# Batched multi-head graph attention with residual, normalisation and guarded general fallback

A Trainium2 kernel in raw Bass, and a series of changes to it. Each change is traced through the code, then its result is given.

For each batch, `fast_pass` runs eight units, one per head and half of the nodes: VectorE and ScalarE compare scores, VectorE masks them with the adjacency, TensorE sums them into `acc`, and GpSimd combines, scales and adds the residual. While a batch runs, the next one is prepared: its `x` chunks and first five `adj` chunks are loaded into `xs` and `stage`, turned by TensorE through the two halves of `tp`, and taken by VectorE. The order of `tp` uses is fixed by `TP_AT`, and `tp_full` and `tp_free` count those uses, so a wait value names one use of one bank. The sync queue moves score rows through the DRAM tensor `rows_d`, and the GpSimd queue loads eight `adj` chunks per batch, each raising `adj_in[i]` by 16. Guards collected on the way set `flag`, and `general_pass` recomputes when it is not zero.

## The inputs

The reference program's inputs, by name, type and shape:

~~~text
x: float32 [8, 2048, 256]
adj: int32 [8, 2048, 2048]
L0_gnn_W: float32 [4, 256, 64]
L0_gnn_a_src: float32 [4, 5, 64]
L0_gnn_a_dst: float32 [4, 5, 64]
L0_gnn_bias: float32 [4, 64]
L0_gnn_ln_gamma: float32 [4, 64]
L0_gnn_ln_beta: float32 [4, 64]
~~~

## The kernel

This version passes the check below. Parts that the changes do not touch are left out, as marked.

~~~python
import numpy as np
from contextlib import ExitStack
import concourse.bass as bass
from concourse import mybir
F32 = mybir.dt.float32
F16 = mybir.dt.float16
BF16 = mybir.dt.bfloat16
F8 = mybir.dt.float8e4
I8 = mybir.dt.int8
U32 = mybir.dt.uint32
I32 = mybir.dt.int32
ALU = mybir.AluOpType
ACT = mybir.ActivationFunctionType
AX = mybir.AxisListType
P = 128
EDGE4 = 0x20202020
NOT_ONE4 = 0xFEFEFEFE
BIG = 2.0 ** 100
QUANTUM = 1.5 * 2.0 ** -40
SCALE = 4096.0
TINY = 2.0 ** -90
SLOPE = 0.01
EPS_HEAD = 1e-6
EPS_OUT = 1e-5
NEG = -1e9
SPAN_LIMIT = 11.0
LOW_LIMIT = 60.0
SIZE_LIMIT = 1e6
H_LIMIT = 15.9
DVE_QUARTERS = (0, 1)
DVE_STEPS = 79
POOL_STEPS = 84
UNIT_STEPS = 28
OUT_STEPS = 4
class Steps:
    def __init__(self, sem):
        self.sem, self.base, self.n = sem, 0, 0
    def rebase(self, base):
        self.base, self.n = base, 0
# ... lines 40 to 47 left out
def wait(eng, sem, value):
    if isinstance(value, int) and value <= 0:
        return
    eng.wait_ge(sem, value)
def adj_resnorm(nc, *tensors):
    with nc.sbuf_tensor("flag", [1, 1], I32) as flag:
        fast_pass(nc, flag, *tensors)
        general_pass(nc, flag, *tensors)
def fast_pass(nc, flag, x, adj, w, a_src, a_dst, bias, gamma, beta, out):
    NB, N, D = x.shape
    H, _, HO = w.shape
    assert (N, D, H, HO) == (2048, 256, 4, 64)
    KB = D // P
    Q = N // 512
    TILES = N // P
    HALF = N // 2
    UNITS = 2 * H
    HT = HALF // P
    E1 = HO + 1
    EX = HO + 2
    WE = H * EX
    ctx = ExitStack()
    with ctx:
        def sb(name, shape, dt):
            return ctx.enter_context(nc.sbuf_tensor(name, shape, dt))
        def psum(name, shape):
            return ctx.enter_context(nc.psum_tensor(name, shape, F32))
        def sem(name):
            return ctx.enter_context(nc.semaphore(name))
# ... lines 77 to 101 left out
        rowf = [sb(f"rowf{i}", [P, H, TILES], F32) for i in range(2)]
        pm = sb("pm", [P, 16], F32)
        mx = sb("mx", [16, 1], F32)
        mmb = sb("mmb", [P, 16], F32)
# ... lines 106 to 128 left out
        rows_d = nc.dram_tensor("score_rows", [NB, 2 * H, N], F32).ap()
        mx_d = nc.dram_tensor("score_bounds", [NB, 16], F32).ap()
# ... lines 131 to 153 left out
        dd_done = sem("dd_done")
        exp_done = sem("exp_done")
        bx_done = sem("bx_done")
        d_done = sem("d_done")
        xtot_done = sem("xtot_done")
        x_prep = sem("x_prep")
        fin1 = sem("fin1")
        fin2 = sem("fin2")
        var1 = sem("var1")
        std1 = sem("std1")
        ln1 = sem("ln1")
        res = sem("res")
        var2 = sem("var2")
        std2 = sem("std2")
        y_done = sem("y_done")
        v_step = sem("v_step")
        p_step = sem("p_step")
        v_cmp = sem("v_cmp")
        hs_done = sem("hs_done")
        scale_done = sem("scale_done")
        settled_at = sem("settled_at")
        flag_in = sem("flag_in")
        flag_sum = sem("flag_sum")
        flag_set = sem("flag_set")
        TP_W, TP_X0, TP_PM0, TP_M0, TP_START, TP_BATCH = 0, 4, 12, 18, 28, 30
        TP_AT = {0: ["m5"], 1: ["m6", "x0"], 2: ["m7", "x1", "x2"], 3: ["x3", "m8"], 4: ["pm", "m9"],
                 5: ["m10"], 6: ["m11"], 7: ["m12"]}
        body_use, at = {}, 0
        for k in range(UNITS):
            for what in TP_AT[k]:
                body_use[what] = at
                at += 6 if what == "pm" else 2
        assert at == TP_BATCH
        def tp_at(b, what, last=False):
            return b * TP_BATCH + (TP_START + body_use[what] - (2 if last and what == "m7" else 0))
        def row_chunk(b, m, s):
            return one(adj, b)[512 * (m // 2):512 * (m // 2) + 512, :].rearrange("(p c) j -> p c j", c=4)[:, 2 * (m % 2) + s, :]
        def one(t, b):
            if isinstance(b, int):
                return t[b]
            return t[bass.ds(b, 1)].rearrange("o n d -> (o n) d")
        def nodes(t, b, q):
            return one(t, b)[512 * q:512 * q + 512, :].rearrange("(p c) d -> p c d", c=4)
        def words(t):
            return t[:].rearrange("p q i c -> p q (i c)").bitcast(U32)
        def loop_batches(eng, steps, per_batch, batch):
            batch(0, 0, True, NB == 1)
            base = steps.base + steps.n if steps else 0
            pairs = (NB - 2) // 2
            assert NB % 2 == 0
# ... lines 204 to 208 left out
                        batch(2 * j + (1 + i), (1 + i) % 2, False, False)
                        assert not steps or steps.n == per_batch, steps.n
                if steps:
                    steps.rebase(base + (NB - 2) * per_batch)
            batch(NB - 1, (NB - 1) % 2, False, True)
        def settled(eng):
            eng.sem_inc(settled_at, 1)
        block = ctx.enter_context(nc.Block())
        @block.sync
        def _(sp):
            def load_x(b, j, last_use):
                wait(sp, tp_full, last_use)
                sp.dma_start(xs[:], nodes(x, b, j)).then_inc(x_in, 16)
            def load_scores(b, k, n):
                half, h = k // H, k % H
                wait(sp, u_done, 4 * (n - 1))
                wait(sp, gl_done, 4 * (n - 1))
                src = one(rows_d, b)[2 * h:2 * h + 1, half * HALF:(half + 1) * HALF]
                sp.dma_start(sB[k % 2][:], src.to_broadcast([P, HALF])).then_inc(sB_in[k % 2], 16)
            def bounds_and_rows(b, nb):
                sp.wait_ge(mx_done, nb + 1)
                dst = one_mx(b)
                sp.dma_start(dst.rearrange("o m -> m o"), mx[:]).then_inc(mx_out, 16)
                sp.wait_ge(mx_out, 16 * nb + 16)
                sp.dma_start(mmb[:], one_mx(b).to_broadcast([P, 16])).then_inc(mx_in, 16)
                for r in range(2):
                    sp.wait_ge(row_done, 2 * nb + r + 1)
                    sp.dma_start(one(rows_d, b)[:, r * HALF:(r + 1) * HALF],
                                 rowb[r].rearrange("p k i -> p (k i)")).then_inc(rows_out, 16)
                sp.wait_ge(rows_out, 32 * nb + 32)
            def one_mx(b):
                return mx_d[b:b + 1] if isinstance(b, int) else mx_d[bass.ds(b, 1)]
            def load_res(b, half, n):
                for g in range(2):
                    wait(sp, y_out, 16 * n)
                    sp.dma_start(xr[:, 4 * g:4 * g + 4, :], nodes(x, b, 2 * half + g)).then_inc(xr_in, 16)
            def store_res(b, half, n):
                sp.wait_ge(y_done, n + 1)
                for g in range(2):
                    sp.dma_start(nodes(out, b, 2 * half + g), xr[:, 4 * g:4 * g + 4, :]).then_inc(y_out, 16)
            for kb in range(KB):
                sp.dma_start(We[:, kb, :, 0:HO], w[:, kb * P:(kb + 1) * P, :].rearrange("h p e -> p h e")
                             ).then_inc(const_in, 16)
            sp.dma_start(aa[0:H, :], a_src[:, 0, :]).then_inc(const_in, 16)
            sp.dma_start(aa[H:2 * H, :], a_dst[:, 0, :]).then_inc(const_in, 16)
            for dst, src in ((gammaB[:], gamma), (betaB[:], beta), (biasB[:].rearrange("p h e -> p (h e)"), bias)):
                sp.dma_start(dst, src.rearrange("(o h) e -> o (h e)", o=1).to_broadcast([P, D])).then_inc(const_in, 16)
            load_x(0, 0, 0)
            for j in range(1, Q):
                load_x(0, j, TP_X0 + 2 * j)
            bounds_and_rows(0, 0)
            load_scores(0, 0, 0)
            load_scores(0, 1, 1)
            def batch(b, par, first, last):
                for k in range(UNITS):
                    n = UNITS * b + k
                    if k == 0 and not first:
                        store_res(b - 1, 0, 2 * b - 2)
                        load_res(b - 1, 1, 4 * b - 2)
                    if k == 3 and not first:
                        store_res(b - 1, 1, 2 * b - 1)
                    if k == 4:
                        load_res(b, 0, 4 * b)
                    if not last and k in (0, 2, 3):
                        for j in {0: (0,), 2: (1, 2), 3: (3,)}[k]:
                            load_x(b + 1, j, tp_at(b, f"x{j - 1}") + 2 if j else (TP_X0 + 8 if first else tp_at(b - 1, "x3") + 2))
                    if not last and k == 4:
                        bounds_and_rows(b + 1, b + 1)
                    if k + 2 < UNITS:
                        load_scores(b, k + 2, n + 2)
                    elif not last:
                        load_scores(b + 1, k + 2 - UNITS, n + 2)
            loop_batches(sp, None, 0, batch)
            store_res(NB - 1, 0, 2 * NB - 2)
            load_res(NB - 1, 1, 4 * NB - 2)
            store_res(NB - 1, 1, 2 * NB - 1)
            sp.wait_ge(y_out, 16 * 4 * NB)
        @block.gpsimd
        def _(pool):
            ps = Steps(p_step)
            def load_adj(b, m, taken):
                for i in range(2):
                    wait(pool, tp_free, taken - 1 + i)
                    pool.dma_start(stage[i][:], row_chunk(b, m, i)).then_inc(adj_in[i], 16)
            def prep_operands(b, par, h, branches=(0, 1)):
                if 0 in branches:
                    pool.wait_ge(bx_done, b + 1)
# ... lines 296 to 317 left out
            def combine(b, par, n, k, g):
                half, h = k // H, k % H
                t0 = half * HT + 4 * g
                if (k, g) == (0, 0):
                    pool.wait_ge(exp_done, 3 * b + 3)
                pool.wait_ge(acc_free, 4 * n + 2 * g + 2)
                a = accS[g][:].rearrange("p t (j s e) -> p t j s e", j=2, s=2)
                hi, lower = a[:, :, :, 0, :], a[:, :, 1, 0, :]
                ps.chain(pool, nc.gpsimd.tensor_tensor(hi, hi, a[:, :, :, 1, :], ALU.add))
                ps.chain(pool, nc.gpsimd.tensor_tensor(
                    lower, lower, rowf[par][:, h, t0:t0 + 4].unsqueeze(2).to_broadcast([P, 4, E1]), ALU.mult))
                nc.gpsimd.tensor_tensor(a[:, :, 0, 0, :], a[:, :, 0, 0, :], lower, ALU.add).then_inc(fin1, 1)
                pool.wait_ge(fin1, 2 * n + g + 1)
            def bc(t):
                return t[:].unsqueeze(1).to_broadcast([P, HT, D])
            def residual_in(n):
                pool.wait_ge(xr_in, 32 * n + 32)
                ps.chain(pool, nc.gpsimd.tensor_tensor(xr[:], xr[:], bc(betaB), ALU.add))
            def residual(par, half, n):
                v = hx[par][:, half * HT:(half + 1) * HT, :, 0:HO]
                g = gammaB[:].rearrange("p (h e) -> p h e", h=H).unsqueeze(1).to_broadcast([P, HT, H, HO])
                pool.wait_ge(ln1, n + 1)
                ps.chain(pool, nc.gpsimd.tensor_tensor(v, v, g, ALU.mult))
                y = xr[:].rearrange("p t (h e) -> p t h e", h=H)
                nc.gpsimd.tensor_tensor(y, y, v, ALU.add).then_inc(res, 1)
                pool.wait_ge(res, n + 1)
            ps.chain(pool, nc.gpsimd.memset(ident[:], 0.0))
            load_adj(0, 0, 0)
            nc.gpsimd.affine_select(out=ident[:], in_=ident[:], compare_op=ALU.not_equal, fill=1.0,
                                    base=0, pattern=[[-1, P]], channel_multiplier=1).then_inc(made, 1)
            for m in range(1, 3):
                load_adj(0, m, TP_M0 + 2 * m)
            pool.wait_ge(const_in, 16 * 7)
            prep_operands(0, 0, 0)
            for m in range(3, 6):
                load_adj(0, m, TP_M0 + 2 * m)
            prep_operands(0, 0, 1)
            prep_operands(0, 0, 2, (0,))
            def batch(b, par, first, last):
                for k in range(UNITS):
                    n = UNITS * b + k
                    if k == 0 and not first:
                        load_adj(b, 5, tp_at(b - 1, "m12") + 2)
                    elif k in (1, 2):
                        load_adj(b, k + 5, tp_at(b, f"m{k + 4}") + 2)
                    elif k > 2 and not last:
                        load_adj(b + 1, k - 3, tp_at(b, f"m{k + 4}") + 2)
                    before = {0: (b, par, 2, (1,)), 1: (b, par, 3, (1,))}.get(k)
                    after = {0: [(b, par, 3, (0,))]}.get(k, [])
                    if k in (6, 7) and not last:
                        before = (b + 1, 1 - par, k - 6, (1 if k == 6 else 0,))
                    if k == 5 and not last:
                        after = [(b + 1, 1 - par, 0, (0,))]
                    if k == 7 and not last:
                        after = [(b + 1, 1 - par, 1, (1,)), (b + 1, 1 - par, 2, (0,))]
                    if k == 0 and not first:
                        combine(b - 1, 1 - par, n - 1, UNITS - 1, 1)
                    elif k > 0:
                        combine(b, par, n - 1, k - 1, 1)
                    if before:
                        prep_operands(*before)
                    combine(b, par, n, k, 0)
                    if k == 1 and not first:
                        residual_in(2 * b - 1)
                        residual(1 - par, 1, 2 * b - 1)
                    if k == 4:
                        residual_in(2 * b)
                    if k == 6:
                        residual(par, 0, 2 * b)
                    for operands in after:
                        prep_operands(*operands)
            loop_batches(pool, ps, POOL_STEPS, batch)
            combine(NB - 1, (NB - 1) % 2, UNITS * NB - 1, UNITS - 1, 1)
            residual_in(2 * NB - 1)
            residual((NB - 1) % 2, 1, 2 * NB - 1)
        @block.scalar
        def _(act):
            def compare(b, k, n, q):
                h = k % H
                if q == 0:
                    act.wait_ge(d_done, b + 1)
                    act.wait_ge(sB_in[k % 2], n_half(b, k) * 16 + 16)
                wait(act, gl_done, 4 * n + q - 1)
                settled(act)
                for c in range(3 if q in DVE_QUARTERS else 4):
                    last = nc.scalar.activation(Us[q % 2][:, :, c], sB[k % 2][:], ACT.Relu,
                                                bias=dpos[:, h, 4 * q + c:4 * q + c + 1], scale=BIG, saturate=False)
# ... lines 405 to 413 left out
            def take_h(b, par, t):
                v = TILES * b + t
                if t % (TILES // 2) == 0:
                    wait(act, res, 2 * b - (3 if t == 0 else 2))
                act.wait_ge(h_full, v + 1)
                nc.scalar.copy(hx[par][:, t, :, :].rearrange("p h e -> p (h e)"), hp[:, t % 2, 0:WE]).then_inc(h_out, 1)
# ... lines 420 to 433 left out
            def stat(which):
                return (vv[:], rs2[:], var2, std2) if which else (lnA[:, 3, :], rs1[:], var1, std1)
            def batch(b, par, first, last):
                for k in range(UNITS):
                    n = UNITS * b + k
                    for q in range(5):
                        if q < 4 and k + 1 < UNITS:
                            compare(b, k + 1, n + 1, q)
                        elif q < 4 and not last:
                            compare(b + 1, 0, n + 1, q)
                        if q > 0:
                            take(n, q - 1)
                        projected = {(2, 1): 0, (2, 3): 1, (3, 1): 2, (4, 1): 3}.get((k, q))
                        if projected is not None and not last:
                            for c in range(4):
                                take_h(b + 1, 1 - par, 4 * projected + c)
                        if q == 2 and not last and k == 5:
                            factors(b + 1, 1 - par)
                    if k in (0, 2) and not first:
                        deviation(2 * b - 1, *stat(k))
                    if k in (4, 7):
                        deviation(2 * b, *stat(k - 4))
# ... lines 456 to 459 left out
        def _(pe):
            def tp_bank(u):
                wait(pe, tp_free, u - 1)
            def turn_x(b, j, u):
                pe.wait_ge(x_in, 16 * (Q * b + j) + 16)
                for kb in range(KB):
                    tp_bank(u + kb)
                    for c in range(4):
                        last = nc.tensor.transpose(tp[:, kb, c * P:(c + 1) * P], xs[:, c, kb * P:(kb + 1) * P], ident[:])
                    last.then_inc(tp_full, 1)
            def project(b, j, u):
                pe.wait_ge(tp_free, u + 2)
                for c in range(4):
                    v = TILES * b + 4 * j + c
                    wait(pe, h_out, v - 1)
                    for kb in range(KB):
                        last = nc.tensor.matmul(hp[:, c % 2, 0:WE], xT[:, kb, c * P:(c + 1) * P],
                                                We[:, kb, :, :].rearrange("p h e -> p (h e)"),
                                                start=(kb == 0), stop=(kb == KB - 1))
                    last.then_inc(h_full, 1)
            def turn_scores(b, u):
                pe.wait_ge(pm_done, b + 1)
                tp_bank(u)
                nc.tensor.transpose(tp[0:16, 0, 0:P], pm[:], ident[:]).then_inc(tp_full, 1)
                pe.wait_ge(sd_done, b + 1)
                for r in range(4):
                    tp_bank(u + 1 + r)
                    for c in range(4):
                        last = nc.tensor.transpose(tp[0:8, (1 + r) % 2, c * P:(c + 1) * P],
                                                   sd[:, 4 * r + c, :, :].rearrange("p h s -> p (h s)"), ident[:])
                    last.then_inc(tp_full, 1)
                pe.wait_ge(xtot_done, b + 1)
                tp_bank(u + 5)
                for kb in range(KB):
                    last = nc.tensor.matmul(tp[:, 1, 0:WE], xtot[:, kb:kb + 1].to_broadcast([P, P]),
                                            We[:, kb, :, :].rearrange("p h e -> p (h e)"),
                                            start=(kb == 0), stop=(kb == KB - 1))
                last.then_inc(tp_full, 1)
            def turn_adj(b, m, u):
                for i in range(2):
                    pe.wait_ge(adj_in[i], 16 * (8 * b + m) + 16)
                    tp_bank(u + i)
                    for q in range(Q):
                        last = nc.tensor.transpose(tp[:, i, q * P:(q + 1) * P],
                                                   stage[i][:, 512 * q:512 * q + 512].bitcast(F32), ident[:])
                    last.then_inc(tp_full, 1)
            def sums(n, k, t):
                h, buf, bank = k % H, k % 2, t % 4
                for q in range(Q):
                    for c in range(4):
                        first = q == 0 and c == 0
                        nc.tensor.matmul(acc[:, bank, 0:2 * E1], Gm[buf][:, q, t * P:(t + 1) * P, c],
                                         Xh[h][:, 4 * q + c, 0:2 * E1], start=first, stop=False, skip_group_check=True)
                        last = nc.tensor.matmul(acc[:, bank, 2 * E1:4 * E1], Lm[buf][:, q, t * P:(t + 1) * P, c],
                                                Xh[h][:, 4 * q + c, 2 * E1:4 * E1], start=False,
                                                stop=(q == Q - 1 and c == 3), skip_group_check=True)
                        if first:
                            nc.tensor.matmul(acc[:, bank, 0:E1], ones[:], hs[:, h, :], start=False, stop=False,
                                             skip_group_check=True)
                return last
            pe.wait_ge(made, 1)
            pe.wait_ge(const_in, 16 * 7)
            for kb in range(KB):
                for h in range(H):
                    last = nc.tensor.transpose(tp[0:HO, kb, h * P:(h + 1) * P], We[:, kb, h, 0:HO], ident[:])
                last.then_inc(tp_full, 1)
            tp_bank(2)
            nc.tensor.transpose(tp[0:HO, 0, 0:8], aa[:], ident[0:8, 0:8]).then_inc(tp_full, 1)
            pe.wait_ge(tp_free, 3)
            tp_bank(3)
            for kb in range(KB):
                for h in range(H):
                    last = nc.tensor.matmul(tp[:, 1, 2 * (H * kb + h):2 * (H * kb + h) + 2], xT[0:HO, kb, h * P:(h + 1) * P],
                                            aT[:, h:h + H + 1:H], start=True, stop=True)
            last.then_inc(tp_full, 1)
            pe.wait_ge(tp_free, 4)
            for j in range(Q):
                turn_x(0, j, TP_X0 + 2 * j)
                project(0, j, TP_X0 + 2 * j)
            turn_scores(0, TP_PM0)
            pe.wait_ge(dset, 1)
            for chunk in range(5):
                turn_adj(0, chunk, TP_M0 + 2 * chunk)
            def batch(b, par, first, last):
                for k in range(UNITS):
                    n = UNITS * b + k
                    def beside(p):
                        chunk = k + 5
                        if chunk < 8 and p == (0 if k == 2 else 2):
                            turn_adj(b, chunk, tp_at(b, f"m{chunk}", last))
                        if not last:
                            turned = {(1, 3): 0, (2, 1): 1, (2, 3): 2, (3, 2): 3}.get((k, p))
                            projected = {(2, 0): 0, (2, 2): 1, (3, 0): 2, (4, 0): 3}.get((k, p))
                            if turned is not None:
                                turn_x(b + 1, turned, tp_at(b, f"x{turned}"))
                            if projected is not None:
                                project(b + 1, projected, tp_at(b, f"x{projected}"))
                        if k == 4 and p == 3 and not last:
                            turn_scores(b + 1, tp_at(b, "pm"))
                        if chunk >= 8 and p == (3 if k in (3, 4) else 2) and not last:
                            turn_adj(b + 1, chunk - 8, tp_at(b, f"m{chunk}"))
                    pe.wait_ge(gl_done, 4 * n + 4)
                    if k < H:
                        pe.wait_ge(x_prep, 4 * b + k + 1)
                    for p in range(HT // 2):
                        wait(pe, acc_free, 4 * n + p - 1)
                        settled(pe)
                        sums(n, k, 2 * p)
                        sums(n, k, 2 * p + 1).then_inc(acc_full, 1)
                        beside(p)
            loop_batches(pe, None, 0, batch)
            pe.wait_ge(flag_in, 1)
            nc.tensor.matmul(tp[0:1, 0, 0:1], guard[:, 0:1], guard[:, 1:2], start=True, stop=True).then_inc(flag_sum, 1)
        @block.vector
        def _(dve):
            vs = Steps(v_step)
            V = nc.vector
            def chain(ins):
                vs.chain(dve, ins)
            def n_half(b, k):
                return (UNITS // 2) * b + k // 2
            def take_x(b, j, u):
                wait(dve, h_full, TILES * b + 4 * j)
                if j == 0:
                    wait(dve, x_prep, H * b)
                for kb in range(KB):
                    dve.wait_ge(tp_full, u + kb + 1)
                    V.tensor_scalar(xT[:, kb, :], tp[:, kb, :], 1.0, None, ALU.mult, ALU.add,
                                    accum_out=xsum[:, kb, j:j + 1]).then_inc(tp_free, 1)
            def scores(b, par):
# ... lines 590 to 593 left out
                view = sd[:].rearrange("p t h s -> p (h s) t")
                V.tensor_reduce(pm[:, 0:8], view, AX.X, ALU.max)
                V.tensor_reduce(pm[:, 8:16], view, AX.X, ALU.min, negate=True).then_inc(pm_done, 1)
                V.tensor_reduce(xtot[:], xsum[:], AX.X, ALU.add).then_inc(xtot_done, 1)
            def feature_guard(par):
                chain(V.tensor_reduce(guard[:, 2:3], hx[par][:, :, :, 0:HO], AX.XYZ, ALU.max, apply_absolute_value=True))
                chain(V.tensor_tensor(viol[:, 3:4], viol[:, 3:4], guard[:, 2:3], ALU.max))
            def bounds(u):
                dve.wait_ge(tp_full, u + 1)
                V.tensor_reduce(mx[:], tp[0:16, 0, 0:P], AX.X, ALU.max).then_inc(tp_free, 1)
                dve.wait_ge(tp_free, u + 1)
                dve.sem_inc(mx_done, 1)
            def rows(b, u):
                wait(dve, h_full, TILES * b + TILES)
                for r in range(4):
                    dve.wait_ge(tp_full, u + 2 + r)
                    V.tensor_copy(rowb[r // 2][:, r % 2, :], tp[0:8, (1 + r) % 2, :]).then_inc(tp_free, 1)
                    if r % 2:
                        dve.wait_ge(tp_free, u + 2 + r)
                        dve.sem_inc(row_done, 1)
            def mean_parts(b, u):
                dve.wait_ge(tp_full, u + 6)
                V.tensor_scalar(hf[:, :, 0:HO], tp[:, 1, 0:WE].rearrange("p (h e) -> p h e", h=H)[:, :, 0:HO], TINY,
                                None, ALU.mult).then_inc(tp_free, 1)
                dve.wait_ge(tp_free, u + 6)
                chain(V.memset(hf[:, :, HO:E1], N * TINY))
                chain(V.tensor_copy(hpart[:, 0], hf[:]))
                chain(V.tensor_tensor(hf[:], hf[:], hpart[:, 0], ALU.subtract))
                chain(V.tensor_copy(hpart[:, 1], hf[:]))
                chain(V.tensor_tensor(hpart[:, 2], hf[:], hpart[:, 1], ALU.subtract))
                wait(dve, x_prep, H * b)
                chain(V.tensor_scalar(hsN[:], hpart[:, 0], ident[:, 0:1], None, ALU.mult))
                chain(V.scalar_tensor_tensor(hsN[:], hpart[:, 1], ident[:, 1:2], hsN[:], ALU.mult, ALU.add))
                V.scalar_tensor_tensor(hsN[:], hpart[:, 2], ident[:, 2:3], hsN[:], ALU.mult, ALU.add
                                       ).then_inc(hs_done, 1)
# ... lines 629 to 642 left out
            def factors_out(b):
                dve.wait_ge(exp_done, 3 * b + 2)
                V.tensor_scalar(Bx[:], Bx[:], SCALE, None, ALU.mult).then_inc(bx_done, 1)
# ... lines 646 to 651 left out
            def take_adj(b, m, u, n_gl):
                half = m // 4
                wait(dve, gl_done, n_gl)
                for i in range(2):
                    dve.wait_ge(adj_in[i], 16 * (8 * b + m) + 16)
                    wait(dve, tp_free, u + i)
                    V.tensor_tensor(seen[:], seen[:], stage[i][:].bitcast(U32), ALU.bitwise_or)
                    at = (2 * (m % 4) + i) * P
                    dve.wait_ge(tp_full, u + i + 1)
                    V.tensor_scalar(Mt[half][:, :, at:at + P], tp[:, i, :].rearrange("p (q i) -> p q i", q=Q).bitcast(U32),
                                    5, EDGE4, ALU.logical_shift_left, ALU.bitwise_and).then_inc(tp_free, 1)
# ... lines 663 to 671 left out
            def masks(k, n, q, tp_done):
                half, buf = k // H, k % 2
                if q == 0:
                    wait(dve, acc_full, 4 * (n - 1))
                    wait(dve, tp_free, tp_done)
                if q in DVE_QUARTERS:
                    dve.wait_ge(v_cmp, len(DVE_QUARTERS) * n + DVE_QUARTERS.index(q) + 1)
                dve.wait_ge(u_done, 4 * n + q + 1)
                u = Us[q % 2][:].rearrange("p i c -> p (i c)").bitcast(U32)
                V.tensor_tensor(words(Gm[buf])[:, q], u, Mt[half][:, q], ALU.bitwise_and)
                V.scalar_tensor_tensor(words(Lm[buf])[:, q], u, 0xFFFFFFFF, Mt[half][:, q], ALU.bitwise_xor,
                                       ALU.bitwise_and).then_inc(gl_done, 1)
            def finish(par, n, k, g):
                half, h = k // H, k % H
                dve.wait_ge(fin1, 2 * n + g + 1)
                chain(V.reciprocal(rdn[:, g, :], accS[g][:, :, HO]))
                num = accS[g][:, :, 0:HO]
                chain(V.tensor_tensor(num, num, rdn[:, g, :].unsqueeze(2).to_broadcast([P, 4, HO]), ALU.mult))
                chain(V.tensor_tensor(num, num, biasB[:, h, :].unsqueeze(1).to_broadcast([P, 4, HO]), ALU.add))
                dst = hx[par][:, half * HT + 4 * g:half * HT + 4 * g + 4, h, 0:HO]
                V.scalar_tensor_tensor(dst, num, 0.0, dst, ALU.max, ALU.add).then_inc(fin2, 1)
# ... lines 693 to 706 left out
            def head_apply(par, half, n):
                v = hx[par][:, half * HT:(half + 1) * HT, :, 0:HO]
                bc = lambda t: t.rearrange("p (t h) -> p t h", h=H).unsqueeze(3).to_broadcast([P, HT, H, HO])
                dve.wait_ge(var1, n + 1)
                chain(V.tensor_tensor(v, v, bc(lnA[:, 4, :]), ALU.subtract))
                dve.wait_ge(std1, n + 1)
                chain(V.reciprocal(rs1[:], rs1[:]))
                V.tensor_tensor(v, v, bc(rs1[:]), ALU.mult).then_inc(ln1, 1)
            def out_stats(n):
                dve.wait_ge(res, n + 1)
                wait(dve, std2, n)
                wait(dve, y_done, n)
                for t in range(HT):
                    last = V.bn_stats(st2[:, t, :], xr[:, t, :])
                chain(last)
                settled(dve)
                for t in range(HT):
                    last = V.bn_aggr(mv[:, t, :], st2[:, t, :])
                chain(last)
                V.tensor_scalar(vv[:], mv[:, :, 1], EPS_OUT, None, ALU.add).then_inc(var2, 1)
# ... lines 727 to 748 left out
            scores(0, 0)
            bounds(TP_PM0)
            rows(0, TP_PM0)
            mean_parts(0, TP_PM0)
            for chunk in range(2):
                take_adj(0, chunk, TP_M0 + 2 * chunk, 0)
            factors_in(0)
            feature_guard(0)
            operands_d(0)
            factors_out(0)
            for chunk in range(2, 4):
                take_adj(0, chunk, TP_M0 + 2 * chunk, 0)
            for q in range(4):
                compare(0, 0, 0, q)
                masks(0, 0, q, TP_M0 + 8)
            take_adj(0, 4, TP_M0 + 8, 0)
            def batch(b, par, first, last):
                for k in range(UNITS):
                    n = UNITS * b + k
                    ahead = (b, k + 1) if k + 1 < UNITS else (b + 1, 0)
                    make = k + 1 < UNITS or not last
                    tp_done = tp_at(b, "m7", last) + 2 if ahead[1] == H else tp_at(b, "m11") + 2 if ahead[1] == 0 else 0
                    def cmp_(q):
                        if make:
                            compare(*ahead, n + 1, q)
                    def msk_(q):
                        if make:
                            masks(ahead[1], n + 1, q, tp_done)
                    def adj_():
                        chunk = k + 5
                        if chunk < 8:
                            take_adj(b, chunk, tp_at(b, f"m{chunk}", last), 4 * UNITS * b)
                        elif not last:
                            n_gl = 4 * UNITS * b + (4 * H if chunk < 12 else 4 * UNITS)
                            take_adj(b + 1, chunk - 8, tp_at(b, f"m{chunk}"), n_gl)
                    if k == 7 and not last:
                        operands_d(b + 1)
                    cmp_(0)
                    cmp_(1)
                    if k == 5 and not last:
                        factors_in(b + 1)
                    msk_(0)
                    if k > 0:
                        finish(par, n - 1, k - 1, 0)
                    elif not first:
                        finish(1 - par, n - 1, UNITS - 1, 0)
                    cmp_(2)
                    if k == 2:
                        adj_()
                    if k == 3 and not first:
                        out_apply(2 * b - 1)
                    if k == 0 and not first:
                        out_apply(2 * b - 2)
                    msk_(1)
                    cmp_(3)
                    if k > 0:
                        finish(par, n - 1, k - 1, 1)
                    elif not first:
                        finish(1 - par, n - 1, UNITS - 1, 1)
                    if k == 2 and not last:
                        take_x(b + 1, 1, tp_at(b, "x1"))
                    if k == 4 and not last:
                        scores(b + 1, 1 - par)
                    if k == 0 and not first:
                        head_stats(1 - par, 1, 2 * b - 1)
                    if k == 1 and not first:
                        head_apply(1 - par, 1, 2 * b - 1)
                    if k == 2 and not first:
                        out_stats(2 * b - 1)
                    msk_(2)
                    if k == 4:
                        head_stats(par, 0, 2 * b)
                    if k == 5:
                        head_apply(par, 0, 2 * b)
                    if k == 6 and not last:
                        feature_guard(1 - par)
                    if k == 7:
                        out_stats(2 * b)
                    if k == 5 and not last:
                        factors_out(b + 1)
                    if k not in (2, 3, 4):
                        adj_()
                    msk_(3)
                    if k in (1, 2, 3) and not last:
                        j = {1: 0, 2: 2, 3: 3}[k]
                        take_x(b + 1, j, tp_at(b, f"x{j}"))
                    if k == 4 and not last:
                        u = tp_at(b, "pm")
                        bounds(u)
                        rows(b + 1, u)
                        mean_parts(b + 1, u)
                    if k in (3, 4):
                        adj_()
            loop_batches(dve, vs, DVE_STEPS, batch)
            par = (NB - 1) % 2
            finish(par, UNITS * NB - 1, UNITS - 1, 0)
            finish(par, UNITS * NB - 1, UNITS - 1, 1)
            out_apply(2 * NB - 2)
            head_stats(par, 1, 2 * NB - 1)
            head_apply(par, 1, 2 * NB - 1)
            out_stats(2 * NB - 1)
            out_apply(2 * NB - 1)
            chain(V.tensor_scalar(seen[:], seen[:], NOT_ONE4, None, ALU.bitwise_and))
            chain(V.tensor_reduce(guard[:, 3:4], seen[:], AX.X, ALU.max))
            chain(V.tensor_scalar(guard[:, 3:4], guard[:, 3:4], 0.0, None, ALU.is_gt))
            for i, limit in enumerate((SPAN_LIMIT, LOW_LIMIT, SIZE_LIMIT, H_LIMIT)):
                last = V.tensor_scalar(viol[:, i:i + 1], viol[:, i:i + 1], limit, None, ALU.is_gt)
            chain(last)
            chain(V.tensor_reduce(guard[:, 0:1], viol[:], AX.X, ALU.max))
            V.tensor_tensor(guard[:, 0:1], guard[:, 0:1], guard[:, 3:4], ALU.max).then_inc(flag_in, 1)
            dve.wait_ge(flag_sum, 1)
            V.tensor_copy(flag[:], tp[0:1, 0, 0:1]).then_inc(flag_set, 1)
def general_pass(nc, flag, x, adj, w, a_src, a_dst, bias, gamma, beta, out):
    NB, N, D = x.shape
    H, _, HO = w.shape
    TY = a_src.shape[1]
    KB = D // P
    TILES = N // P
    ES = 2 * TY
    SC = H * ES
    ctx = ExitStack()
    with ctx:
        def sb(name, shape, dt=F32):
            return ctx.enter_context(nc.sbuf_tensor("g_" + name, shape, dt))
        def psum(name, shape):
            return ctx.enter_context(nc.psum_tensor("g_" + name, shape, F32))
        def sem(name):
            return ctx.enter_context(nc.semaphore("g_" + name))
        hx = sb("hx", [P, TILES, H, HO])
        ho = sb("ho", [P, TILES, D])
        sc = sb("sc", [P, TILES, SC])
        rows = sb("rows", [SC, N])
        dB = sb("dB", [P, TY, N])
        adjI = sb("adjI", [P, N], I32)
# ... lines 883 to 911 left out
        rows_d = nc.dram_tensor("all_score_rows", [SC, N], F32).ap()
# ... lines 913 to 945 left out
        def _(sp):
            with sp.If(sp.value_load(flag[0:1, 0:1]) != 0):
# ... lines 948 to 958 left out
                with sp.Fori(0, NB) as b:
# ... lines 960 to 964 left out
                    sp.wait_ge(h_taken, (b + 1) * TILES + 1)
                    sp.dma_start(rows_d, rows[:]).then_inc(rows_out, 16)
                    sp.wait_ge(rows_out, (b + 1) * 16)
                    sp.sem_inc(rows_free, 1)
# ... lines 969 to 1035 left out
                def project(v):
                    pe.wait_ge(x_in, (v + 1) * 16)
                    for kb in range(KB):
                        last = nc.tensor.transpose(tr[:, 0, kb * P:(kb + 1) * P], xin[:, kb * P:(kb + 1) * P], ident[:])
                    last.then_inc(x_turned, 1)
                    pe.wait_ge(xT_done, v + 1)
                    for kb in range(KB):
                        flags = dict(start=(kb == 0), stop=(kb == KB - 1))
                        nc.tensor.matmul(pr[:, 0, 0:D], xT[:, kb], Wf[:, kb].rearrange("p h e -> p (h e)"), **flags)
                    for kb in range(KB):
                        flags = dict(start=(kb == 0), stop=(kb == KB - 1))
                        nc.tensor.matmul(pr[:, 1, 0:SC], xT[:, kb], Ws[:, kb], **flags)
                    for kb in range(KB):
                        flags = dict(start=(kb == 0), stop=(kb == KB - 1))
                        last = nc.tensor.matmul(ao[0:SC, 0:P], Ws[:, kb], xT[:, kb], **flags)
                    last.then_inc(h_full, 1)
# ... lines 1052 to 1068 left out
        def _(dve):
            V = nc.vector
            with dve.If(dve.value_load(flag[0:1, 0:1]) != 0):
# ... lines 1072 to 1085 left out
                def unit(s, u, h, r):
# ... lines 1087 to 1090 left out
                    for t in range(TY):
                        to = wt if t == 0 else part
                        s.chain(dve, V.tensor_scalar(part[:], dB[:, t, :], es[:, t:t + 1], None, ALU.add))
                        s.chain(dve, V.scalar_tensor_tensor(to[:], adjF[:], t + 1.0, part[:], ALU.is_equal, ALU.mult))
# ... lines 1095 to 1112 left out
                with dve.Fori(0, NB) as b:
                    dve.wait_ge(rows_free, b + 1)
                    settled(dve)
                    with dve.Fori(0, TILES) as t:
# ... lines 1117 to 1122 left out
                        V.tensor_copy(sc[:, bass.ds(t, 1)], pr[:, 1:2, 0:SC])
                        V.tensor_copy(rows[:, bass.ds(t * P, P)], ao[0:SC, 0:P]).then_inc(h_taken, 1)
                    dve.wait_ge(h_taken, (b + 1) * TILES + 1)
                    for h in range(H):
# ... lines 1127 to 1144 left out
_INS = ["x", "adj", "L0_gnn_W", "L0_gnn_a_src", "L0_gnn_a_dst", "L0_gnn_bias", "L0_gnn_ln_gamma", "L0_gnn_ln_beta"]
def kernel(**inputs):
# ... lines 1147 to 1152 left out
    for name in _INS:
        a = _np.ascontiguousarray(inputs[name])
        arrays[f"in_{name}_dram"] = a
        args.append(nc.dram_tensor(f"in_{name}_dram", a.shape, _mybir.dt.from_np(a.dtype), kind="ExternalInput").ap())
    out = nc.dram_tensor("out_0_dram", inputs["x"].shape, _mybir.dt.float32, kind="ExternalOutput").ap()
# ... lines 1158 to 1161 left out
~~~

## The check

Each version is built for the chip and then run in the instruction-level simulator with its race detector on. The run must end, and the outputs must be finite and agree with the reference within bounds. A version can fail by a data race (a PSUM bank conflict among them), a semaphore race, a deadlock, NaN or inf, wrong values, a read of memory that it has not written, or a refusal by the build. The simulator fills memory that was never written with NaN and refuses most reads of bytes that still belong to an earlier tile.

## Change 1, to the kernel above

~~~diff
--- before.py
+++ after.py
@@ -477,10 +477,11 @@
                                                 We[:, kb, :, :].rearrange("p h e -> p (h e)"),
                                                 start=(kb == 0), stop=(kb == KB - 1))
                     last.then_inc(h_full, 1)
-            def turn_scores(b, u):
+            def turn_bounds(b, u):
                 pe.wait_ge(pm_done, b + 1)
                 tp_bank(u)
                 nc.tensor.transpose(tp[0:16, 0, 0:P], pm[:], ident[:]).then_inc(tp_full, 1)
+            def turn_scores(b, u):
                 pe.wait_ge(sd_done, b + 1)
                 for r in range(4):
                     tp_bank(u + 1 + r)
@@ -536,6 +537,7 @@
             for j in range(Q):
                 turn_x(0, j, TP_X0 + 2 * j)
                 project(0, j, TP_X0 + 2 * j)
+            turn_bounds(0, TP_PM0)
             turn_scores(0, TP_PM0)
             pe.wait_ge(dset, 1)
             for chunk in range(5):
@@ -555,8 +557,11 @@
                             if projected is not None:
                                 project(b + 1, projected, tp_at(b, f"x{projected}"))
                         if k == 4 and p == 3 and not last:
+                            turn_bounds(b + 1, tp_at(b, "pm"))
+                        if k == 5 and p == 0 and not last:
                             turn_scores(b + 1, tp_at(b, "pm"))
-                        if chunk >= 8 and p == (3 if k in (3, 4) else 2) and not last:
+                            turn_adj(b + 1, 1, tp_at(b, "m9"))
+                        if chunk >= 8 and k != 4 and p == (3 if k in (3, 5) else 2) and not last:
                             turn_adj(b + 1, chunk - 8, tp_at(b, f"m{chunk}"))
                     pe.wait_ge(gl_done, 4 * n + 4)
                     if k < H:
~~~

The change splits `turn_bounds` out of `turn_scores` and moves the loop's score transposes and the `m9` chunk to unit 5 at `p == 0`, and `m10` to `p == 3`. Two things are to be checked: whether the TensorE issue order still matches the `tp_full` and `tp_free` counts, and whether TensorE can reach unit 5 while the unchanged VectorE code waits in `rows` at the end of unit 4.

Within a batch `TP_AT` numbers the uses of `tp`: `pm` holds 16 to 21, `m9` 22 and 23, `m10` 24 and 25. `turn_bounds` at unit 4, `p == 3` makes use 16. At unit 5, `p == 0`, `turn_scores` makes 17 to 21 and `turn_adj(b + 1, 1, tp_at(b, "m9"))` makes 22 and 23; `k != 4` drops the old call, and `m10` follows at `p == 3`. VectorE takes `bounds`, `rows`, `mean_parts`, `m9`, `m10` in that sequence, so every `tp_full` and `tp_free` value names the same use on both engines.

VectorE enters `rows` after `msk_(3)` of unit 4, which is unit 5's fourth mask quarter, so the `gl_done` count `4 * n + 4` that admits TensorE to unit 5 is already complete. At `p == 0` the `acc_free` wait is `4 * n - 1`, a count of unit 4. `xtot_done` comes from `scores`, run before `msk_(2)`, and chunk 1 from the head of GpSimd unit 4. The sync queue, which awaits `row_done` in its unit 4, holds back unit 6's scores, and TensorE does not need those at unit 5's `p == 0`. None of these lies behind the wait in `rows`, so TensorE fills the banks that VectorE then empties.

Verdict: it passes the check.

Result: the version passed the check.

## Change 2, to the kernel above

~~~diff
--- before.py
+++ after.py
@@ -382,6 +382,8 @@
                         residual(1 - par, 1, 2 * b - 1)
                     if k == 4:
                         residual_in(2 * b)
+                    if k == 5 and not last:
+                        load_adj(b + 1, 2, tp_at(b, "m9") + 2)
                     if k == 6:
                         residual(par, 0, 2 * b)
                     for operands in after:
~~~

The change adds a `load_adj(b + 1, 2, ...)` call to the GpSimd batch in unit 5, after the first `combine` of that unit. Two things are to be checked: whether each `adj` chunk raises `adj_in[i]` by 16 exactly once, as the waits in `turn_adj` and `take_adj` count, and whether every write to `stage[i]` follows the last read of the chunk before it.

In unit 5 the head of the GpSimd loop takes `elif k > 2 and not last`, whose call `load_adj(b + 1, k - 3, tp_at(b, f"m{k + 4}") + 2)` is chunk 2 with the release of `m9`. The new line issues the same chunk with the same wait. One batch therefore raises each `adj_in[i]` by 144, where `turn_adj` and `take_adj` count 128.

In batch 0 `m9` is uses 50 and 51 of `tp`, so both loads wait for `tp_free` of 51 before they write `stage[0]`. TensorE reads the first load in `turn_adj` for `m10`, use 52, after the sums of `p == 2`; its release is count 53. The second load also follows `combine(b, par, n, k, 0)`, whose `acc_free` wait `4 * n + 2` covers two of the unit's four pairs and so reaches back to `p == 1` only.

Nothing places the second write of `stage[0]` after the `m10` transposes that read it, which is a data race. The surplus on `adj_in[i]` would mislead the waits for chunk 3, but those come in unit 6.

Verdict: it fails with a data race.

Result: the version failed with a data race.

~~~text
RaceCondition: Single-core race (core 0)
WRITE(stage0) without proper synchronization with prior op READ(stage0) which is PE instruction #1782, but this WRITE is only synchronized with PE instructions through #1715. The current op is SDMA packets on SWDGE queue 0 (qPoolDynamic) engines 0,1,2,3,4,5,6,7,8,9,10,11,12,13,14,15 (#22 on engine 0).
Prior Instruction I-6371 :  PE Matmult wait:S[tp_free]>=51 out=[dt.float32@tp_set:[[1024, 128], [1, 128]]] in=[dt.float32@ident_set:[[128, 128], [1, 128]], dt.float32@stage0_set:[[512, 128], [1, 128]]] start_tensor_calc=True stop_tensor_calc=True is_transpose=True tile_size=(128, 128) tile_position=(0, 0) 
[cut]
~~~

## Change 3, on top of change 1

This one passes the check and is taken as given; later changes start from it.

~~~diff
--- before.py
+++ after.py
@@ -170,14 +170,13 @@
         p_step = sem("p_step")
         v_cmp = sem("v_cmp")
         hs_done = sem("hs_done")
-        scale_done = sem("scale_done")
         settled_at = sem("settled_at")
         flag_in = sem("flag_in")
         flag_sum = sem("flag_sum")
         flag_set = sem("flag_set")
         TP_W, TP_X0, TP_PM0, TP_M0, TP_START, TP_BATCH = 0, 4, 12, 18, 28, 30
-        TP_AT = {0: ["m5"], 1: ["m6", "x0"], 2: ["m7", "x1", "x2"], 3: ["x3", "m8"], 4: ["pm", "m9"],
-                 5: ["m10"], 6: ["m11"], 7: ["m12"]}
+        TP_AT = {0: ["m5"], 1: ["m6", "x0"], 2: ["m7", "x1", "x2"], 3: ["x3", "m8"], 4: ["pm"],
+                 5: ["m9", "m10"], 6: ["m11"], 7: ["m12"]}
         body_use, at = {}, 0
         for k in range(UNITS):
             for what in TP_AT[k]:
@@ -225,12 +224,13 @@
                 wait(sp, gl_done, 4 * (n - 1))
                 src = one(rows_d, b)[2 * h:2 * h + 1, half * HALF:(half + 1) * HALF]
                 sp.dma_start(sB[k % 2][:], src.to_broadcast([P, HALF])).then_inc(sB_in[k % 2], 16)
-            def bounds_and_rows(b, nb):
+            def pass_bounds(b, nb):
                 sp.wait_ge(mx_done, nb + 1)
                 dst = one_mx(b)
                 sp.dma_start(dst.rearrange("o m -> m o"), mx[:]).then_inc(mx_out, 16)
                 sp.wait_ge(mx_out, 16 * nb + 16)
                 sp.dma_start(mmb[:], one_mx(b).to_broadcast([P, 16])).then_inc(mx_in, 16)
+            def pass_rows(b, nb):
                 for r in range(2):
                     sp.wait_ge(row_done, 2 * nb + r + 1)
                     sp.dma_start(one(rows_d, b)[:, r * HALF:(r + 1) * HALF],
@@ -256,7 +256,8 @@
             load_x(0, 0, 0)
             for j in range(1, Q):
                 load_x(0, j, TP_X0 + 2 * j)
-            bounds_and_rows(0, 0)
+            pass_bounds(0, 0)
+            pass_rows(0, 0)
             load_scores(0, 0, 0)
             load_scores(0, 1, 1)
             def batch(b, par, first, last):
@@ -272,8 +273,9 @@
                     if not last and k in (0, 2, 3):
                         for j in {0: (0,), 2: (1, 2), 3: (3,)}[k]:
                             load_x(b + 1, j, tp_at(b, f"x{j - 1}") + 2 if j else (TP_X0 + 8 if first else tp_at(b - 1, "x3") + 2))
-                    if not last and k == 4:
-                        bounds_and_rows(b + 1, b + 1)
+                    if not last and k == 5:
+                        pass_bounds(b + 1, b + 1)
+                        pass_rows(b + 1, b + 1)
                     if k + 2 < UNITS:
                         load_scores(b, k + 2, n + 2)
                     elif not last:
@@ -358,9 +360,9 @@
                     n = UNITS * b + k
                     if k == 0 and not first:
                         load_adj(b, 5, tp_at(b - 1, "m12") + 2)
-                    elif k in (1, 2):
-                        load_adj(b, k + 5, tp_at(b, f"m{k + 4}") + 2)
-                    elif k > 2 and not last:
+                    elif k == 1:
+                        load_adj(b, 6, tp_at(b, "m5") + 2)
+                    elif k > 2 and k != 5 and not last:
                         load_adj(b + 1, k - 3, tp_at(b, f"m{k + 4}") + 2)
                     before = {0: (b, par, 2, (1,)), 1: (b, par, 3, (1,))}.get(k)
                     after = {0: [(b, par, 3, (0,))]}.get(k, [])
@@ -379,9 +381,14 @@
                     combine(b, par, n, k, 0)
                     if k == 1 and not first:
                         residual_in(2 * b - 1)
+                    if k == 1:
+                        load_adj(b, 7, tp_at(b, "m6") + 2)
+                    if k == 1 and not first:
                         residual(1 - par, 1, 2 * b - 1)
                     if k == 4:
                         residual_in(2 * b)
+                    if k == 5 and not last:
+                        load_adj(b + 1, 2, tp_at(b, "m9") + 2)
                     if k == 6:
                         residual(par, 0, 2 * b)
                     for operands in after:
@@ -779,8 +786,7 @@
                     def msk_(q):
                         if make:
                             masks(ahead[1], n + 1, q, tp_done)
-                    def adj_():
-                        chunk = k + 5
+                    def adj_(chunk=k + 5):
                         if chunk < 8:
                             take_adj(b, chunk, tp_at(b, f"m{chunk}", last), 4 * UNITS * b)
                         elif not last:
@@ -798,6 +804,10 @@
                     elif not first:
                         finish(1 - par, n - 1, UNITS - 1, 0)
                     cmp_(2)
+                    if k == 5 and not last:
+                        rows(b + 1, tp_at(b, "pm"))
+                        mean_parts(b + 1, tp_at(b, "pm"))
+                        adj_(9)
                     if k == 2:
                         adj_()
                     if k == 3 and not first:
@@ -823,26 +833,23 @@
                     msk_(2)
                     if k == 4:
                         head_stats(par, 0, 2 * b)
-                    if k == 5:
+                    if k == 6:
                         head_apply(par, 0, 2 * b)
-                    if k == 6 and not last:
-                        feature_guard(1 - par)
                     if k == 7:
                         out_stats(2 * b)
+                    if k == 7 and not last:
+                        feature_guard(1 - par)
                     if k == 5 and not last:
                         factors_out(b + 1)
-                    if k not in (2, 3, 4):
+                    if k in (0, 1, 6, 7):
                         adj_()
                     msk_(3)
                     if k in (1, 2, 3) and not last:
                         j = {1: 0, 2: 2, 3: 3}[k]
                         take_x(b + 1, j, tp_at(b, f"x{j}"))
                     if k == 4 and not last:
-                        u = tp_at(b, "pm")
-                        bounds(u)
-                        rows(b + 1, u)
-                        mean_parts(b + 1, u)
-                    if k in (3, 4):
+                        bounds(tp_at(b, "pm"))
+                    if k in (3, 5):
                         adj_()
             loop_batches(dve, vs, DVE_STEPS, batch)
             par = (NB - 1) % 2
~~~

## Change 4, on top of change 3

~~~diff
--- before.py
+++ after.py
@@ -170,6 +170,7 @@
         p_step = sem("p_step")
         v_cmp = sem("v_cmp")
         hs_done = sem("hs_done")
+        scale_done = sem("scale_done")
         settled_at = sem("settled_at")
         flag_in = sem("flag_in")
         flag_sum = sem("flag_sum")
@@ -360,9 +361,9 @@
                     n = UNITS * b + k
                     if k == 0 and not first:
                         load_adj(b, 5, tp_at(b - 1, "m12") + 2)
-                    elif k == 1:
-                        load_adj(b, 6, tp_at(b, "m5") + 2)
-                    elif k > 2 and k != 5 and not last:
+                    elif k in (1, 2):
+                        load_adj(b, k + 5, tp_at(b, f"m{k + 4}") + 2)
+                    elif k > 2 and not last:
                         load_adj(b + 1, k - 3, tp_at(b, f"m{k + 4}") + 2)
                     before = {0: (b, par, 2, (1,)), 1: (b, par, 3, (1,))}.get(k)
                     after = {0: [(b, par, 3, (0,))]}.get(k, [])
@@ -381,9 +382,6 @@
                     combine(b, par, n, k, 0)
                     if k == 1 and not first:
                         residual_in(2 * b - 1)
-                    if k == 1:
-                        load_adj(b, 7, tp_at(b, "m6") + 2)
-                    if k == 1 and not first:
                         residual(1 - par, 1, 2 * b - 1)
                     if k == 4:
                         residual_in(2 * b)
~~~

The change restores the general `load_adj` conditions at the head of each GpSimd unit, removes the separate chunk 7 load in unit 1, and declares `scale_done` again. Two things are to be checked: whether the `tp_free` wait for `m9` at the head of unit 5 can be met before `combine` runs, and whether each chunk's load into `stage[i]` is issued once, matching `adj_in[i]`.

VectorE releases `m9` in `adj_(9)`, which stands before `finish(par, n - 1, k - 1, 1)`, the line that needs the `combine` at the start of GpSimd unit 5. The earlier `finish` uses `fin1` from GpSimd's unit 4, and TensorE turns `m9` at `p == 0` with chunk 1 loaded in unit 4. The head wait of unit 5 can be met before `combine`.

The version it starts from holds `load_adj(b + 1, 2, tp_at(b, "m9") + 2)` under `if k == 5 and not last`, and the diff leaves that line. With the restored head, chunk 2 is loaded twice. In batch 0 `m9` is uses 50 and 51, so both loads wait for `tp_free` of 51 before writing `stage[0]`.

The second load also follows `combine(b, par, n, k, 0)`, whose `acc_free` wait `4 * n + 2` reaches TensorE's sums of `p == 1`. The `m10` transposes read the first load after the sums of `p == 3`, and their first release is count 53. Nothing orders the second write after those reads, a data race. The extra 16 on `adj_in[i]` misleads chunk 3's waits only in unit 6.

Verdict: it fails with a data race.

Result: the version failed with a data race.

~~~text
RaceCondition: Single-core race (core 0)
WRITE(stage0) without proper synchronization with prior op READ(stage0) which is PE instruction #1848, but this WRITE is only synchronized with PE instructions through #1715. The current op is SDMA packets on SWDGE queue 0 (qPoolDynamic) engines 0,1,2,3,4,5,6,7,8,9,10,11,12,13,14,15 (#22 on engine 0).
Prior Instruction I-6439 :  PE Matmult wait:S[tp_free]>=51 out=[dt.float32@tp_set:[[1024, 128], [1, 128]]] in=[dt.float32@ident_set:[[128, 128], [1, 128]], dt.float32@stage0_set:[[512, 128], [1, 128]]] start_tensor_calc=True stop_tensor_calc=True is_transpose=True tile_size=(128, 128) tile_position=(0, 0) 
[cut]
~~~
